# Transformer block with biased attention and a 4-bit quantised gated feed-forward network

A Trainium2 kernel in raw Bass, and a series of changes to it. Each change is traced through the code, then its result is given.

Three blocks run in turn: `project_block` forms q, k and v and quantises the weights, `attend_block` computes attention, and `ffn_block` handles the output projection, norms and feed-forward part. Attention runs 64 steps of 64 ticks. In each tick the PE writes one score tile into a ring of three PSUM banks, ScalarE writes its Exp into one of eight `probs` slots, and the PE later accumulates groups of four slots into `pvbank`. Meanwhile the PE and VectorE work out the row maxima of later steps through the two `mbank` tensors, and the preceding step's context passes through a ring bank to be transposed and normalised. Explicit semaphores order the engines; `exped`, `pv`, `score`, `mslot`, `ctx_copied` and `ctx_norm` count finished work against thresholds derived from the step number.

## The inputs

The reference program's inputs, by name, type and shape:

~~~text
L0_attn_inputs: float32 [4, 2048, 256]
L0_attn_Wq: float32 [256, 256]
L0_attn_bq: float32 [256]
L0_attn_Wk: float32 [256, 256]
L0_attn_bk: float32 [256]
L0_attn_Wv: float32 [256, 256]
L0_attn_bv: float32 [256]
L0_attn_Wo: float32 [256, 256]
L0_attn_bo: float32 [256]
L0_ffn_w_gate: float32 [704, 256]
L0_ffn_w_up: float32 [704, 256]
L0_ffn_w_down: float32 [256, 704]
~~~

## The kernel

This version passes the check below. Parts that the changes do not touch are left out, as marked.

~~~python
import numpy as np
import concourse.bass as bass
from concourse import mybir
from contextlib import ExitStack
B, S, E = 4, 2048, 256
H, D = 16, 16
F = 704
TOK = B * S
P = 128
HG = 4
NG = H // HG
UNITS = B * NG
QC = 512
STEPS = UNITS * (S // QC)
KT = S // P
PARTS = 3
BIAS_ROWS = 2 * PARTS
MAX_ROWS = 2
K_MAX = 6 * D + BIAS_ROWS
K_ALL = K_MAX + MAX_ROWS
ROW = HG * S
CHUNK = 512
CHUNKS = TOK // CHUNK
TILES = TOK // P
EPS = 1e-5
FP4_TIE = 1.0 - 2.0 ** -23
EXP_BITS = 0x7F800000
TICKS = HG * KT
SLOTS = HG * (QC // P) * 2
PER_GROUP = SLOTS // KT
CTX_GROUP, MAXT_GROUP = 2, 14
MAX_GROUPS = 13
EARLY = PER_GROUP * (KT - MAX_GROUPS)
def ring_order():
    order = []
    for g in range(KT):
        if g == CTX_GROUP:
            order.append(("ctx", 0))
        if g == MAXT_GROUP:
            order.append(("maxt", 0))
        order += [("score", HG * g + h) for h in range(HG)]
    return order
RING = ring_order()
RING_AT = {what: n for n, what in enumerate(RING)}
def fp32():
    return mybir.dt.float32
def quantise(nc, dve, x, q, scale, tmp, nb, done, first, before_scale=None, before_q=None):
    ALU, AX = mybir.AluOpType, mybir.AxisListType
    i32 = mybir.dt.int32
    amax, rs, t = tmp
    s_amax, s_scale, s_rs, s_xn, s_a, s_c, s_t, s_q = done
    n = first + 1
    x3 = x.rearrange("p (b w) -> p b w", w=16)
    q3 = q.rearrange("p (b w) -> p b w", w=16)
    nc.vector.tensor_reduce(amax, x3, axis=AX.X, op=ALU.max, apply_absolute_value=True).then_inc(s_amax, 1)
    dve.wait_ge(s_amax, n)
    if before_scale:
        before_scale()
    nc.vector.tensor_scalar(scale, amax, 1.0 / 6.0, 1e-12, ALU.mult, ALU.max).then_inc(s_scale, 1)
    dve.wait_ge(s_scale, n)
    nc.vector.reciprocal(rs, scale).then_inc(s_rs, 1)
    dve.wait_ge(s_rs, n)
    if before_q:
        before_q()
    shape = list(x3.shape)
    nc.vector.scalar_tensor_tensor(q3, x3, FP4_TIE, rs.unsqueeze(2).to_broadcast(shape),
                                   ALU.mult, ALU.mult).then_inc(s_xn, 1)
    dve.wait_ge(s_xn, n)
    nc.vector.tensor_scalar(t.bitcast(i32), q.bitcast(i32), EXP_BITS, None, ALU.bitwise_and).then_inc(s_a, 1)
    dve.wait_ge(s_a, n)
    nc.vector.tensor_scalar(t, t, 1.0, 1.5 * 2.0 ** 22, ALU.max, ALU.mult).then_inc(s_c, 1)
    dve.wait_ge(s_c, n)
    nc.vector.tensor_tensor(q, q, t, ALU.add).then_inc(s_t, 1)
    dve.wait_ge(s_t, n)
    nc.vector.tensor_tensor(q, q, t, ALU.subtract).then_inc(s_q, 1)
def project_block(nc, io, keep, scratch):
    ACT, ALU = mybir.ActivationFunctionType, mybir.AluOpType
    f32, bf16 = fp32(), mybir.dt.bfloat16
    with ExitStack() as ctx:
        sb = lambda n, s, d=f32: ctx.enter_context(nc.sbuf_tensor(n, s, d))
        sem = lambda n: ctx.enter_context(nc.semaphore(n))
# ... lines 82 to 89 left out
        bank = {n: ctx.enter_context(nc.psum_tensor(f"proj_{n}", [P, 2 * CHUNK], f32)) for n in "qkv"}
        tbank = ctx.enter_context(nc.psum_tensor("wt_bank", [P, 2, 512], f32))
# ... lines 92 to 108 left out
        STORES = 16 * 4
# ... lines 110 to 123 left out
        with nc.Block() as block:
            @block.sync
            def _(sp):
# ... lines 127 to 142 left out
                def chunk(v, j, last):
# ... lines 144 to 146 left out
                    for n in "qk":
                        sp.wait_ge(lo[n], 2 * v + j + 1)
                        for m in range(2):
                            for g in range(2):
# ... lines 151 to 164 left out
            def _(pe):
                pe.wait_ge(wloaded, 6 * 16)
                def chunk(v, j, first):
                    c = 2 * v + j
                    pe.wait_ge(x_loaded[j], 16 * v + 16)
# ... lines 170 to 190 left out
                for n, (src, rows, cols, _, after) in enumerate(groups):
                    pe.wait_ge(w_done, after)
                    if n >= 2:
                        pe.wait_ge(wt_evac, n - 1)
                    for i, a in enumerate(src):
                        mm = nc.tensor.transpose(tbank[0:cols, n % 2, i * rows:(i + 1) * rows], a, keep["ident"][0:rows, 0:rows])
                    mm.then_inc(wt_done, 1)
            @block.scalar
            def _(act):
                act.wait_ge(wloaded, 6 * 16)
                nc.scalar.mul(biasq4[:], bias["q"][:], 0.25).then_inc(bias_done, 1)
                act.wait_ge(bias_done, 1)
                use = {"q": (biasq4, 0.25), "k": (bias["k"], 1.0)}
                def chunk(v, j, first):
                    c = 2 * v + j
                    for n in "qk":
                        act.wait_ge(proj[n], c + 1)
                        if not (first and j == 0):
                            act.wait_ge(resid[n], c)
                            act.wait_ge(hi[n], c)
                        for m in range(2):
                            nc.scalar.activation(full[n][:, m, :], bank[n][:, m * CHUNK:(m + 1) * CHUNK], ACT.Identity,
                                                 bias=use[n][0][:, m:m + 1], scale=use[n][1]).then_inc(full_done[n], 1)
                        act.wait_ge(full_done[n], 2 * c + 2)
                        if not first:
                            act.wait_ge(stored[n][j], STORES * v)
                        nc.scalar.copy(parts[n][j][:, 0], full[n][:]).then_inc(hi[n], 1)
                    for n in "qk":
                        act.wait_ge(resid[n], c + 1)
                        nc.scalar.copy(parts[n][j][:, 1], rest[n][:]).then_inc(mid[n], 1)
                for j in range(2):
                    chunk(0, j, True)
                with act.Fori(1, CHUNKS // 2) as v:
                    for j in range(2):
                        chunk(v, j, False)
                for n, (src, rows, cols, out, _) in enumerate(groups):
                    act.wait_ge(wt_done, n + 1)
                    a = tbank[0:cols, n % 2, 0:len(src) * rows]
                    if len(out.shape) == 3:
                        a = a.rearrange("p (c n) -> p c n", n=rows)
                    nc.scalar.copy(out, a).then_inc(wt_evac, 1)
            @block.vector
            def _(dve):
                dve.wait_ge(wloaded, 6 * 16)
                def chunk(v, j, first):
                    c = 2 * v + j
                    for n in "qk":
                        dve.wait_ge(hi[n], c + 1)
                        if not (first and j == 0):
                            dve.wait_ge(lo[n], c)
                        nc.vector.tensor_tensor(rest[n][:], full[n][:], parts[n][j][:, 0], ALU.subtract).then_inc(resid[n], 1)
                    dve.wait_ge(proj["v"], c + 1)
                    nc.vector.tensor_tensor(keep["v"][:, bass.ds(c * 4, 4), :],
                                            bank["v"][:].rearrange("p (t e) -> p t e", e=E),
                                            bv[:].unsqueeze(1).to_broadcast([P, 4, E]), ALU.add).then_inc(v_done, 1)
                    for n in "qk":
                        dve.wait_ge(mid[n], c + 1)
                        nc.vector.tensor_tensor(parts[n][j][:, 2], rest[n][:], parts[n][j][:, 1], ALU.subtract).then_inc(lo[n], 1)
                for j in range(2):
                    chunk(0, j, True)
                with dve.Fori(1, CHUNKS // 2) as v:
                    for j in range(2):
                        chunk(v, j, False)
                dve.wait_ge(ffnw_loaded, 5 * 16)
                for n, (x, rows, nb) in enumerate(slices):
                    q = wq[0:rows, 0:nb * 16]
                    quantise(nc, dve, x, q, wsc[0:rows, 0:nb],
                             (amax[0:rows, 0:nb], wrs[0:rows, 0:nb], wt[0:rows, 0:nb * 16]), nb, q_sems, n,
                             before_scale=(lambda: dve.wait_ge(w_done, n)) if n else None)
                    dve.wait_ge(q_sems[7], n + 1)
                    nc.vector.tensor_tensor(x.rearrange("p (b w) -> p b w", w=16), q.rearrange("p (b w) -> p b w", w=16),
                                            wsc[0:rows, 0:nb].unsqueeze(2).to_broadcast([rows, nb, 16]),
                                            ALU.mult).then_inc(w_done, 1)
def attend_block(nc, io, keep, scratch):
    ACT, ALU, AX = mybir.ActivationFunctionType, mybir.AluOpType, mybir.AxisListType
    f32, bf16 = fp32(), mybir.dt.bfloat16
    QT = QC // P
    with ExitStack() as ctx:
        sb = lambda n, s, d=f32: ctx.enter_context(nc.sbuf_tensor(n, s, d))
        ps = lambda n, s: ctx.enter_context(nc.psum_tensor(n, s, f32))
        sem = lambda n: ctx.enter_context(nc.semaphore(n))
        qst = sb("q_stack", [K_ALL, 2 * ROW], bf16)
        kst = sb("k_stack", [K_ALL, 2 * ROW], bf16)
        vb = [sb(f"v_step{j}", [P, KT, HG, 32]) for j in range(2)]
        probs = sb("probs", [P, 2 * HG, QC])
        ctxT = sb("ctxT", [P, QC])
        ctxn = sb("ctxn", [P, QT, HG * D])
        rden = sb("rden", [P, QT, HG])
        smax = sb("slot_max", [P, SLOTS])
        negm = sb("neg_max", [P, QT, HG])
        mparts = sb("max_parts", [P, QT, 2, HG], bf16)
        mrows = sb("max_rows", [2 * HG, QC], bf16)
        mbank = [ps(f"max_bank{i}", [P, 1024]) for i in range(2)]
        ring = [ps(f"ring{i}", [P, QC]) for i in range(3)]
        pvbank = ps("pv_bank", [P, QC])
        loaded, score, exped = sem("qk_loaded"), sem("score_done"), sem("exp_done")
        mscore, mslot = sem("max_scores_done"), sem("slot_max_done")
        pv, v_ready, ones_ready = sem("pv_done"), sem("v_ready"), sem("ones_ready")
        ctx_copied, ctx_tr, ctx_rden = sem("ctx_copied"), sem("ctx_transposed"), sem("ctx_rden")
        ctx_norm, ctx_stored = sem("ctx_normed"), sem("ctx_stored")
        m_neg, m_hi, m_lo, m_tr = sem("m_neg"), sem("m_hi"), sem("m_lo"), sem("m_transposed")
        m_evac, m_rows = sem("m_evac"), sem("m_rows_loaded")
        v_set = sem("v_set")
        ones = sb("ones", [P, KT, HG, 1])
        CONST_LOADS, UNIT_LOADS = 2 * 16, 10 * 16
        def unit(it):
            return it // 2
        def keys_at(it):
            return (it & 2) * (ROW // 2)
        def queries_at(it):
            return keys_at(it) + (it & 1) * (2 * QC)
        def after(it, j):
            return (it, 1) if j == 0 else (it + 1, 0)
        LAST = STEPS // 2 - 1
        def registers(eng, name, n):
            return [eng.alloc_register(f"{name}{i}") for i in range(n)]
        def held(eng, reg, value, most):
            if isinstance(value, int):
                return value
            eng.reg_mov(reg, value)
            return eng.snap(reg, min_val=0, max_val=most)
        def over_steps(eng, body):
            for j in range(2):
                body(0, j, j == 0, False)
            with eng.Fori(1, LAST) as it:
                for j in range(2):
                    body(it, j, False, False)
            for j in range(2):
                body(LAST, j, False, j == 1)
        with nc.Block() as block:
            @block.sync
            def _(sp):
                for par in range(2):
                    sp.dma_start(kst[6 * D:K_ALL, par * ROW:(par + 1) * ROW], io["krows"]).then_inc(loaded, 16)
                def load(u, par):
                    at = par * ROW
                    qsrc = scratch["q"][bass.ds(u, 1)].rearrange("u p (d h) t -> (u p d) (h t)", h=HG)
                    ksrc = scratch["k"][bass.ds(u, 1)].rearrange("u p (d h) t -> (u p d) (h t)", h=HG)
                    row = 0
                    for n in (3, 2, 1):
                        sp.dma_start(qst[row:row + n * D, bass.ds(at, ROW)], qsrc[0:n * D, :]).then_inc(loaded, 16)
                        row += n * D
                    sp.dma_start(qst[row:row + BIAS_ROWS, bass.ds(at, ROW)],
                                 io["qrows"][bass.ds(u % NG, 1)].rearrange("g r t -> (g r) t")).then_inc(loaded, 16)
                    row = 0
                    for part, n in enumerate((3, 2, 1)):
                        for _ in range(n):
                            sp.dma_start(kst[row:row + D, bass.ds(at, ROW)],
                                         ksrc[part * D:(part + 1) * D, :]).then_inc(loaded, 16)
                            row += D
                def store_max(it, j):
                    sp.wait_ge(m_evac, 2 * it + j + 1)
                    dst = qst[K_MAX:K_ALL, :].rearrange("r (a h t) -> r a h t", a=2, h=HG)
                    dst = dst[:, bass.ds(unit(it) % 2, 1), :, bass.ds(((it % 2) * 2 + j) * QC, QC)]
                    sp.dma_start(dst.rearrange("r a h t -> r (a h) t"), mrows[:, :]).then_inc(m_rows, 16)
                cdst = scratch["ctx"].rearrange("(b c t p) (g e) -> b c g p t e", b=B, c=S // QC, p=P, g=NG)
                def store_ctx(it, j):
                    sp.wait_ge(ctx_norm, 2 * it + j + 1)
                    d = cdst[bass.ds(unit(it) // NG, 1), bass.ds((it % 2) * 2 + j, 1), bass.ds(unit(it) % NG, 1)]
                    sp.dma_start(d.rearrange("b c g p t e -> p (b c g t) e"), ctxn[:]).then_inc(ctx_stored, 16)
                load(0, 0)
                store_max(0, 0)
                def four_steps(u, first, last):
                    if not last:
                        if not first:
                            sp.wait_ge(score, 4 * TICKS * u)
                        load(u + 1, (u + 1) % 2)
                    for i in range(4):
                        it, j = 2 * u + i // 2, i % 2
                        if not (first and i == 0):
                            store_ctx(*((it, 0) if j else (it - 1, 1)))
                        if not (last and i == 3):
                            store_max(*after(it, j))
# ... lines 364 to 367 left out
                store_ctx(LAST, 1)
                sp.wait_ge(ctx_stored, 16 * STEPS)
            @block.gpsimd
            def _(pool):
# ... lines 372 to 375 left out
                def copy(it, j):
                    nc.gpsimd.tensor_tensor(vb[j][:, :, :, D:D + 1], ones[:], ones[:], ALU.mult).then_inc(ones_ready, 1)
                    u = unit(it)
                    src = keep["v"][:, bass.ds((u // NG) * KT, KT), bass.ds((u % NG) * (HG * D), HG * D)]
                    nc.gpsimd.tensor_copy(vb[j][:, :, :, 0:D], src.rearrange("p t (h d) -> p t h d", h=HG)).then_inc(v_ready, 1)
                for j in range(2):
                    copy(0, j)
                with pool.Fori(1, LAST + 1) as it:
                    for j in range(2):
                        pool.wait_ge(pv, KT * (2 * it + j - 1))
                        copy(it, j)
            @block.tensor
            def _(pe):
                def max_slot(b, kb, n):
                    qt, h, half = n // (2 * HG), n // 2 % HG, n % 2
                    kb = kb + (h * S + half * 1024)
                    for i in range(2):
                        mm = nc.tensor.matmul(mbank[n % 2][:, i * 512:(i + 1) * 512],
                                              qst[0:K_MAX, bass.ds(b + (h * S + qt * P), P)],
                                              kst[0:K_MAX, bass.ds(kb + i * 512, 512)], start=True, stop=True)
                    mm.then_inc(mscore, 1)
                def max_transposes(step, bank):
                    pe.wait_ge(m_lo, step + 1)
                    out = ring[bank][:].bitcast(bf16)
                    for t in range(QT):
                        mm = nc.tensor.transpose(out[0:2 * HG, t * P:(t + 1) * P],
                                                 mparts[:, t].rearrange("p a h -> p (a h)"), keep["ident16"][:])
                    mm.then_inc(m_tr, 1)
                def pv_group(exps, step, j, g):
                    pe.wait_ge(exped, exps + HG * (g + 1))
                    if g == 0:
                        pe.wait_ge(ones_ready, step + 1)
                        pe.wait_ge(v_ready, step + 1)
                    for h in range(HG):
                        mm = nc.tensor.matmul(pvbank[32 * h:32 * h + 32, :], vb[j][:, g, h, :],
                                              probs[:, (HG * g + h) % (2 * HG), :], start=g == 0, stop=g == KT - 1)
                    mm.then_inc(pv, 1)
                def ring_free(n, step, exps, first):
                    what, t = RING[n - 3]
                    if n < 3:
                        if first:
                            return
                        step, exps = step - 1, exps - TICKS
                    if what == "score":
                        pe.wait_ge(exped, exps + (t + 1))
                    elif what == "ctx":
                        if not first:
                            pe.wait_ge(ctx_norm, step)
                    else:
                        pe.wait_ge(m_evac, step + 2)
                pe.wait_ge(loaded, CONST_LOADS + UNIT_LOADS)
                for n in range(SLOTS):
                    if n >= 2:
                        pe.wait_ge(mslot, n - 1)
                    max_slot(0, 0, n)
                max_transposes(0, RING_AT["maxt", 0] % 3)
                for n in range(EARLY):
                    pe.wait_ge(mslot, SLOTS + n - 1)
                    max_slot(QC, 0, n)
                regs = registers(pe, "pe_base", 8)
                held_values = [None] * 8
                def step_body(it, j, first, last):
                    if j == 0 or isinstance(it, int):
                        held_values[:] = [
                            held(pe, regs[0], 2 * it, STEPS),
                            held(pe, regs[1], 2 * TICKS * it, TICKS * STEPS),
                            held(pe, regs[2], 2 * SLOTS * it, SLOTS * STEPS),
                            held(pe, regs[3], keys_at(it), ROW),
                            held(pe, regs[4], queries_at(it), ROW + 2 * QC),
                            held(pe, regs[5], keys_at(it + 1), ROW),
                            held(pe, regs[6], queries_at(it + 1), ROW + 2 * QC),
                            held(pe, regs[7], CONST_LOADS + UNIT_LOADS * (unit(it + 1) + 1), UNIT_LOADS * UNITS * 2)]
                    step, exps, slots_done, keys, queries, keys2, queries2, loads = held_values
                    step, exps, slots_done = step + j, exps + TICKS * j, slots_done + SLOTS * j
                    queries, queries2 = queries + QC * j, queries2 + QC * j
                    keys1, queries1 = (keys, queries + QC) if j == 0 else (keys2, queries2 - QC)
                    pe.get_value_cache().nocache = True
                    pe.wait_ge(m_rows, 16 * (step + 1))
                    no_second = isinstance(it, int) and it == LAST
                    for g in range(KT):
                        if g == CTX_GROUP and not first:
                            n = RING_AT["ctx", 0]
                            ring_free(n, step, exps, first)
                            pe.wait_ge(ctx_copied, step)
                            for t in range(QT):
                                mm = nc.tensor.transpose(ring[n % 3][:, t * P:(t + 1) * P],
                                                         ctxT[:, t * P:(t + 1) * P], keep["ident"][:])
                            mm.then_inc(ctx_tr, 1)
                        if g == MAXT_GROUP and not last:
                            n = RING_AT["maxt", 0]
                            ring_free(n, step, exps, first)
                            max_transposes(step + 1, n % 3)
                        if g == MAX_GROUPS and not no_second:
                            pe.wait_ge(loaded, loads)
                        for h in range(HG):
                            t = HG * g + h
                            n = RING_AT["score", t]
                            if not (last and RING[n - 3][0] == "maxt"):
                                ring_free(n, step, exps, first)
                            nc.tensor.matmul(ring[n % 3][:], kst[0:K_ALL, bass.ds(keys + (h * S + g * P), P)],
                                             qst[0:K_ALL, bass.ds(queries + h * S, QC)],
                                             start=True, stop=True).then_inc(score, 1)
                            if h % 2 == 0:
                                slot = EARLY + PER_GROUP * g + h // 2
                                if slot < SLOTS and not last:
                                    pe.wait_ge(mslot, slots_done + (SLOTS + slot - 1))
                                    max_slot(queries1, keys1, slot)
                                elif slot >= SLOTS and not no_second:
                                    pe.wait_ge(mslot, slots_done + (SLOTS + slot - 1))
                                    max_slot(queries2, keys2, slot - SLOTS)
                        if g:
                            if g == 1 and not first:
                                pe.wait_ge(ctx_copied, step)
                            pv_group(exps, step, j, g - 1)
                        elif not first:
                            pv_group(exps - TICKS, step, 1 - j, KT - 1)
                    pe.get_value_cache().nocache = False
                over_steps(pe, step_body)
                pv_group(TICKS * (STEPS - 1), STEPS - 1, 1, KT - 1)
                n = RING_AT["ctx", 0]
                pe.wait_ge(exped, TICKS * STEPS)
                pe.wait_ge(ctx_copied, STEPS)
                for t in range(QT):
                    mm = nc.tensor.transpose(ring[n % 3][:, t * P:(t + 1) * P], ctxT[:, t * P:(t + 1) * P], keep["ident"][:])
                mm.then_inc(ctx_tr, 1)
            @block.scalar
            def _(act):
                def evacuate_max(step):
                    act.wait_ge(m_tr, step + 1)
                    nc.scalar.copy(mrows[:], ring[RING_AT["maxt", 0] % 3][:].bitcast(bf16)[0:2 * HG, 0:QC]).then_inc(m_evac, 1)
                def copy_ctx(step):
                    act.wait_ge(pv, KT * (step + 1))
                    nc.scalar.copy(ctxT[:], pvbank[:]).then_inc(ctx_copied, 1)
                evacuate_max(0)
                regs = registers(act, "act_base", 3)
                def step_body(it, j, first, last):
                    step = held(act, regs[0], 2 * it + j, STEPS)
                    scores = held(act, regs[1], TICKS * (2 * it + j), TICKS * STEPS)
                    groups = held(act, regs[2], KT * (2 * it + j), KT * STEPS)
                    act.get_value_cache().nocache = True
                    for t in range(TICKS):
                        g = t // HG
                        if t % HG == 0 and not (first and g < 2):
                            act.wait_ge(pv, groups + (g - 1))
                        if t == HG and not first:
                            copy_ctx(step - 1)
                        if t == HG * MAXT_GROUP and not last:
                            evacuate_max(step + 1)
                        act.wait_ge(score, scores + (t + 1))
                        nc.scalar.activation(probs[:, t % (2 * HG), :], ring[RING_AT["score", t] % 3][:],
                                             ACT.Exp).then_inc(exped, 1)
                    act.get_value_cache().nocache = False
                over_steps(act, step_body)
                copy_ctx(STEPS - 1)
            @block.vector
            def _(dve):
                def reduce_slot(slots, n):
                    dve.wait_ge(mscore, slots + (n + 1))
                    nc.vector.tensor_reduce(smax[:, n:n + 1], mbank[n % 2][:], axis=AX.X, op=ALU.max).then_inc(mslot, 1)
                def finish_max(slots, step):
                    dve.wait_ge(mslot, slots + SLOTS)
                    if not (isinstance(step, int) and step == 0):
                        dve.wait_ge(m_lo, step)
                    nc.vector.tensor_reduce(negm[:].rearrange("p t h -> p (t h)"), smax[:].rearrange("p (n a) -> p n a", a=2),
                                            axis=AX.X, op=ALU.max, negate=True).then_inc(m_neg, 1)
                    dve.wait_ge(m_neg, step + 1)
                    nc.vector.tensor_copy(mparts[:, :, 0, :], negm[:]).then_inc(m_hi, 1)
                    dve.wait_ge(m_hi, step + 1)
                    nc.vector.tensor_tensor(mparts[:, :, 1, :], negm[:], mparts[:, :, 0, :], ALU.subtract).then_inc(m_lo, 1)
                def norm_ctx(step, first_store):
                    a = ring[RING_AT["ctx", 0] % 3][:].rearrange("p (t h e) -> p t h e", t=QT, h=HG)
                    dve.wait_ge(ctx_tr, step + 1)
                    if not first_store:
                        dve.wait_ge(ctx_stored, 16 * step)
                    nc.vector.reciprocal(rden[:], a[:, :, :, D]).then_inc(ctx_rden, 1)
                    dve.wait_ge(ctx_rden, step + 1)
                    nc.vector.tensor_tensor(ctxn[:].rearrange("p t (h d) -> p t h d", h=HG), a[:, :, :, 0:D],
                                            rden[:].unsqueeze(3).to_broadcast([P, QT, HG, D]), ALU.mult).then_inc(ctx_norm, 1)
                for n in range(SLOTS):
                    reduce_slot(0, n)
                finish_max(0, 0)
                for n in range(EARLY):
                    reduce_slot(SLOTS, n)
                at = EARLY + PER_GROUP * CTX_GROUP
                regs = registers(dve, "dve_base", 2)
                def step_body(it, j, first, last):
                    step = held(dve, regs[0], 2 * it + j, STEPS)
                    slots = held(dve, regs[1], SLOTS * (2 * it + j + 1), SLOTS * STEPS)
                    if last:
                        norm_ctx(step - 1, False)
                        return
                    dve.get_value_cache().nocache = True
                    for n in range(EARLY, SLOTS):
                        if n == at and not first:
                            norm_ctx(step - 1, isinstance(it, int) and step == 1)
                        reduce_slot(slots, n)
                    finish_max(slots, step + 1)
                    if not (isinstance(it, int) and it == LAST):
                        for n in range(EARLY):
                            reduce_slot(slots + SLOTS, n)
                    dve.get_value_cache().nocache = False
                over_steps(dve, step_body)
                norm_ctx(STEPS - 1, False)
def ffn_block(nc, io, keep, scratch):
    ACT, ALU, AX = mybir.ActivationFunctionType, mybir.AluOpType, mybir.AxisListType
    f32 = fp32()
    NB1, NB2 = E // 16, F // 16
    HT = 6
    with ExitStack() as ctx:
        sb = lambda n, s, d=f32: ctx.enter_context(nc.sbuf_tensor(n, s, d))
        ps = lambda n, s: ctx.enter_context(nc.psum_tensor(n, s, f32))
        sem = lambda n: ctx.enter_context(nc.semaphore(n))
        wo = sb("wo", [P, 2, E])
        bo = sb("bo_all", [P, E])
# ... lines 590 to 605 left out
        G = ps("gu_bank", [P, 4, 512])
        HB, TB, OB, DB = ps("h_bank", [P, 512]), ps("t_bank", [P, 512]), ps("o_bank", [P, 512]), ps("d_bank", [P, 512])
# ... lines 608 to 618 left out
        def over_tiles(eng, body):
            for i in range(-1, 4):
                body(i // 4, i % 4)
            with eng.Fori(1, TILES // 4 - 1) as v:
                for j in range(4):
                    body(v, j)
            for i in range(TILES - 4, TILES + 3):
                body(i // 4, i % 4)
        def tile(v, j, off):
            v2, j2 = v + (j + off) // 4, (j + off) % 4
            n = 4 * v2 + j2
            if isinstance(v, int) and not 0 <= n < TILES:
                return None
            return n, v2, j2
        def positive(n):
            return not isinstance(n, int) or n > 0
        with nc.Block() as block:
# ... lines 636 to 639 left out
                def load(t):
                    n, v2, j2 = t
                    for dst, src in ((cx, scratch["ctx"]), (xn, io["x"])):
                        sp.dma_start(dst[:, j2, :], src[bass.ds(n * P, P), :]).then_inc(in_loaded[j2], 16)
                for n in range(4):
                    load((n, 0, n))
                def body(v, j):
                    here, ahead, done = tile(v, j, 0), tile(v, j, 4), tile(v, j, -3)
                    if here and ahead:
                        sp.wait_ge(s["c_tr"], here[0] + 1)
                        sp.wait_ge(s["xb_done"], here[0] + 1)
                        load(ahead)
                    if done:
                        n, v2, j2 = done
                        sp.wait_ge(s["out_done"], n + 1)
                        sp.dma_start(io["out"][bass.ds(n * P, P), :], ot[:, j2 % 2, :]).then_inc(out_stored[j2 % 2], 16)
# ... lines 656 to 659 left out
            def _(pool):
# ... lines 661 to 664 left out
                def rsqrt(i, n):
                    pool.wait_ge(s[f"ag{i + 1}"], n + 1)
                    nc.gpsimd.tensor_tensor(ve[i][:], mv[i][:, 1:2], eps[:], ALU.add).then_inc(s[f"ve{i + 1}"], 1)
                    pool.wait_ge(s[f"ve{i + 1}"], n + 1)
                    nc.gpsimd.tensor_tensor(rstd[i][:], ve[i][:], mhalf[:], ALU.pow).then_inc(s[f"rstd{i + 1}"], 1)
                def scale(out, q, sc, nb):
                    return nc.gpsimd.tensor_tensor(out[:].rearrange("p (b w) -> p b w", w=16), q[:].rearrange("p (b w) -> p b w", w=16),
                                                   sc[:].unsqueeze(2).to_broadcast([P, nb, 16]), ALU.mult)
# ... lines 673 to 758 left out
            @block.scalar
            def _(act):
                def body(v, j):
                    if t := tile(v, j, 1):
                        act.wait_ge(s["c_tr"], t[0] + 1)
                        nc.scalar.copy(cT[:], HB[:, 0:2 * P]).then_inc(s["cT_done"], 1)
                    if t := tile(v, j, -1):
                        act.wait_ge(s["x_tr"], t[0] + 1)
                        nc.scalar.copy(xqT[:], TB[:, 0:2 * P]).then_inc(s["xqT_done"], 1)
                        act.wait_ge(s["gu"], t[0] + 1)
                        nc.scalar.activation(sg[:], G[:, 0:2, 0:F // 2], ACT.Silu).then_inc(s["silu"], 1)
                    if t := tile(v, j, -2):
                        act.wait_ge(s["ha_tr"], t[0] + 1)
                        nc.scalar.copy(hqT[:, 0:3 * P], HB[:, 0:3 * P]).then_inc(s["ha_done"], 1)
                        act.wait_ge(s["hb_tr"], t[0] + 1)
                        nc.scalar.copy(hqT[:, 3 * P:5 * P], TB[:, 0:2 * P]).then_inc(s["hb_half"], 1)
                        nc.scalar.copy(hqT[0:64, 5 * P:6 * P], TB[0:64, 2 * P:3 * P]).then_inc(s["hb_done"], 1)
# ... lines 776 to 778 left out
            def _(dve):
                def body(v, j):
                    here, gate, done = tile(v, j, 0), tile(v, j, -1), tile(v, j, -3)
                    def stats(i, src, n):
                        dve.wait_ge(s["y1" if i == 0 else "z1"], n + 1)
                        nc.vector.bn_stats(st[i][:], src[:]).then_inc(s[f"st{i + 1}"], 1)
                        dve.wait_ge(s[f"st{i + 1}"], n + 1)
                    def aggregate(i):
                        nc.vector.bn_aggr(mv[i][:], st[i][:]).then_inc(s[f"ag{i + 1}"], 1)
# ... lines 788 to 805 left out
                    if here:
# ... lines 807 to 811 left out
                        dve.wait_ge(s["x1_done"], n + 1)
                        free = (lambda: dve.wait_ge(s["xq_done"], n)) if positive(n) else None
                        quantise(nc, dve, x1[:, j2, :], q1[:], sc1[:], (am1[:], rs1[:], t1[:]), NB1, s_q1, n, before_scale=free)
                    if done:
# ... lines 816 to 820 left out
                    if gate:
# ... lines 822 to 824 left out
                        dve.wait_ge(s["h_done"], n + 1)
                        free = (lambda: dve.wait_ge(s["hq_done"], n)) if positive(n) else None
                        quantise(nc, dve, h[:], q2[:], sc2[:], (am2[:], rs2[:], t2[:]), NB2, s_q2, n, before_scale=free)
                over_tiles(dve, body)
def build(nc, io):
    f32, bf16 = fp32(), mybir.dt.bfloat16
    scratch = {
        "q": nc.dram_tensor("q_parts", (UNITS, PARTS, D * HG, S), bf16, kind="Internal").ap(),
        "k": nc.dram_tensor("k_parts", (UNITS, PARTS, D * HG, S), bf16, kind="Internal").ap(),
        "ctx": nc.dram_tensor("context", (TOK, E), f32, kind="Internal").ap(),
    }
    with ExitStack() as ctx:
        sb = lambda n, s, d=f32: ctx.enter_context(nc.sbuf_tensor(n, s, d))
        keep = {"ident": sb("ident", [P, P]), "ident16": sb("ident16", [P, P], bf16),
                "gu": sb("gate_up_T", [P, 2, 2, F]), "down": sb("down_T", [P, 6, E])}
        with ExitStack() as vctx:
            keep["v"] = vctx.enter_context(nc.sbuf_tensor("v_all", [P, TOK // P, E], f32))
# ... lines 842 to 844 left out
def bfloat16_bits(x):
    u = np.ascontiguousarray(x, np.float32).view(np.uint32)
    return ((u + 0x7FFF + ((u >> 16) & 1)) >> 16).astype(np.uint16)
# ... lines 848 to 862 left out
def kernel(**inputs):
# ... lines 864 to 876 left out
    io = {n: nc.dram_tensor(f"in_{n}", v.shape, mybir.dt.from_np(v.dtype), kind="ExternalInput").ap()
# ... lines 878 to 880 left out
    io["out"] = nc.dram_tensor("out", (TOK, E), fp32(), kind="ExternalOutput").ap()
# ... lines 882 to 885 left out
~~~

## The check

Each version is built for the chip and then run in the instruction-level simulator with its race detector on. The run must end, and the outputs must be finite and agree with the reference within bounds. A version can fail by a data race (a PSUM bank conflict among them), a semaphore race, a deadlock, NaN or inf, wrong values, a read of memory that it has not written, or a refusal by the build. The simulator fills memory that was never written with NaN and refuses most reads of bytes that still belong to an earlier tile.

## Change 1, to the kernel above

~~~diff
--- before.py
+++ after.py
@@ -295,10 +295,8 @@
         CONST_LOADS, UNIT_LOADS = 2 * 16, 10 * 16
         def unit(it):
             return it // 2
-        def keys_at(it):
-            return (it & 2) * (ROW // 2)
-        def queries_at(it):
-            return keys_at(it) + (it & 1) * (2 * QC)
+        def base(it, j):
+            return (unit(it) % 2) * ROW + ((it % 2) * 2 + j) * QC
         def after(it, j):
             return (it, 1) if j == 0 else (it + 1, 0)
         LAST = STEPS // 2 - 1
@@ -431,24 +429,20 @@
                 max_transposes(0, RING_AT["maxt", 0] % 3)
                 for n in range(EARLY):
                     pe.wait_ge(mslot, SLOTS + n - 1)
-                    max_slot(QC, 0, n)
-                regs = registers(pe, "pe_base", 8)
-                held_values = [None] * 8
+                    max_slot(base(0, 1), 0, n)
+                regs = registers(pe, "pe_base", 10)
                 def step_body(it, j, first, last):
-                    if j == 0 or isinstance(it, int):
-                        held_values[:] = [
-                            held(pe, regs[0], 2 * it, STEPS),
-                            held(pe, regs[1], 2 * TICKS * it, TICKS * STEPS),
-                            held(pe, regs[2], 2 * SLOTS * it, SLOTS * STEPS),
-                            held(pe, regs[3], keys_at(it), ROW),
-                            held(pe, regs[4], queries_at(it), ROW + 2 * QC),
-                            held(pe, regs[5], keys_at(it + 1), ROW),
-                            held(pe, regs[6], queries_at(it + 1), ROW + 2 * QC),
-                            held(pe, regs[7], CONST_LOADS + UNIT_LOADS * (unit(it + 1) + 1), UNIT_LOADS * UNITS * 2)]
-                    step, exps, slots_done, keys, queries, keys2, queries2, loads = held_values
-                    step, exps, slots_done = step + j, exps + TICKS * j, slots_done + SLOTS * j
-                    queries, queries2 = queries + QC * j, queries2 + QC * j
-                    keys1, queries1 = (keys, queries + QC) if j == 0 else (keys2, queries2 - QC)
+                    nit, nj = after(it, j)
+                    step = held(pe, regs[0], 2 * it + j, STEPS)
+                    keys = held(pe, regs[1], (unit(it) % 2) * ROW, ROW)
+                    queries = held(pe, regs[2], base(it, j), ROW + S - QC)
+                    exps = held(pe, regs[3], TICKS * (2 * it + j), TICKS * STEPS)
+                    slots_done = held(pe, regs[4], SLOTS * (2 * it + j), SLOTS * STEPS)
+                    keys1 = held(pe, regs[5], (unit(nit) % 2) * ROW, ROW)
+                    queries1 = held(pe, regs[6], base(nit, nj), ROW + S - QC)
+                    keys2 = held(pe, regs[7], (unit(it + 1) % 2) * ROW, ROW)
+                    queries2 = held(pe, regs[8], base(it + 1, j), ROW + S - QC)
+                    loads = held(pe, regs[9], CONST_LOADS + UNIT_LOADS * (unit(it + 1) + 1), UNIT_LOADS * UNITS * 2)
                     pe.get_value_cache().nocache = True
                     pe.wait_ge(m_rows, 16 * (step + 1))
                     no_second = isinstance(it, int) and it == LAST
@@ -517,7 +511,10 @@
                         g = t // HG
                         if t % HG == 0 and not (first and g < 2):
                             act.wait_ge(pv, groups + (g - 1))
-                        if t == HG and not first:
+                        act.wait_ge(score, scores + (t + 1))
+                        nc.scalar.activation(probs[:, t % (2 * HG), :], ring[RING_AT["score", t] % 3][:],
+                                             ACT.Exp).then_inc(exped, 1)
+                        if t == HG + 1 and not first:
                             copy_ctx(step - 1)
                         if t == HG * MAXT_GROUP and not last:
                             evacuate_max(step + 1)
@@ -566,9 +563,9 @@
                         return
                     dve.get_value_cache().nocache = True
                     for n in range(EARLY, SLOTS):
+                        reduce_slot(slots, n)
                         if n == at and not first:
                             norm_ctx(step - 1, isinstance(it, int) and step == 1)
-                        reduce_slot(slots, n)
                     finish_max(slots, step + 1)
                     if not (isinstance(it, int) and it == LAST):
                         for n in range(EARLY):
~~~

The change recomputes the PE addresses and counts per step in ten registers, with `base` for the queries, adds an Exp and its `score` wait above `copy_ctx` while keeping the later pair, and places `norm_ctx` after `reduce_slot`. Two things are to be checked: whether `exped` rises by exactly the `TICKS` per step that `ring_free` and `pv_group` count, and whether `reduce_slot` at `at` can finish before `norm_ctx` releases the ring.

Each pass of `for t in range(TICKS)` issues two Exps, each with `.then_inc(exped, 1)`, so a step raises `exped` by 128 while `exps` advances by 64. In step 0 at `t` = 0 the guard `not (first and g < 2)` skips the `pv` wait, and neither `copy_ctx` nor `evacuate_max` is called. Both Exps wait for `score` at 1 and write `probs[:, 0, :]` from `ring[0]`. The second wait is already met, and ScalarE waits for no `exped` between them. The Trainium skill's ScalarE page says back-to-back ACTIVATEs overlap, so issue order does not complete the first write. The race detector meets two unordered writes of `probs`.

The doubled count is a second fault: `ring_free` for score 4 wants `exped` at 2, meaning tick 1, and tick 0 alone supplies it. It needs those increments, so it follows the double write.

`at` is 10. `max_slot` 10 is issued at `g` = 2, `h` = 0; the wait on `ctx_norm` belongs to score 10, at `h` = 2. `reduce_slot` can finish first, so that place holds.

Verdict: it fails with a data race.

Result: the version failed with a data race.

~~~text
RaceCondition: Single-core race (core 0)
WRITE(probs) without proper synchronization with prior op WRITE(probs) which is Activation instruction #145, but this WRITE is only synchronized with Activation instructions through #144.
Prior Instruction I-6583 : ACT Activation wait:S[score_done]>=1 out=[dt.float32@probs_set:[[4096, 128], [1, 512]]] in=[dt.float32@ring0_set:[[512, 128], [1, 512]], 0, 1, 0] func=ActivationFunctionType.Exp  update:S[exp_done]++1
Current Instruction I-6585 : ACT Activation wait:S[score_done]>=1 out=[dt.float32@probs_set:[[4096, 128], [1, 512]]] in=[dt.float32@ring0_set:[[512, 128], [1, 512]], 0, 1, 0] func=ActivationFunctionType.Exp  update:S[exp_done]++1
~~~

## Change 2, to the kernel above

~~~diff
--- before.py
+++ after.py
@@ -517,7 +517,10 @@
                         g = t // HG
                         if t % HG == 0 and not (first and g < 2):
                             act.wait_ge(pv, groups + (g - 1))
-                        if t == HG and not first:
+                        act.wait_ge(score, scores + (t + 1))
+                        nc.scalar.activation(probs[:, t % (2 * HG), :], ring[RING_AT["score", t] % 3][:],
+                                             ACT.Exp).then_inc(exped, 1)
+                        if t == HG + 1 and not first:
                             copy_ctx(step - 1)
                         if t == HG * MAXT_GROUP and not last:
                             evacuate_max(step + 1)
~~~

The change adds a `score` wait and an Exp into `probs` ahead of the `copy_ctx` and `evacuate_max` calls, keeps the existing pair after them, and shifts `copy_ctx` to tick `HG + 1`. Two things are to be checked: whether each `exped` count reached means that the tick it stands for is complete, and whether every Exp reads its `ring` bank before the PE refills it.

After tick `t` of step 0 `exped` stands at 2(t + 1), because both Exps of a tick carry `.then_inc(exped, 1)`. `pv_group` for group 0 waits for `exped` at 4, meaning ticks 0 to 3; ticks 0 and 1 alone bring that count, with slots 2 and 3 of `probs` still to be written. A count reached therefore does not stand for its tick.

The two Exps of tick 0 also share their target. Both wait for `score` at 1, both write `probs[:, 0, :]`, and with `first` set and `t` = 0 only the second `score` wait, already met, stands between them. The Trainium skill's ScalarE page has back-to-back ACTIVATEs overlapping, so the second write is not ordered behind the first. The race detector stops at this pair on `probs`.

For the ring, score 3 reuses `ring[0]` and `ring_free` asks for `exped` at 1. The first Exp of tick 0 supplies that while the second still has `ring[0]` to read. This fault needs a finished Exp and so comes after the double write.

Verdict: it fails with a data race.

Result: the version failed with a data race.

~~~text
RaceCondition: Single-core race (core 0)
WRITE(probs) without proper synchronization with prior op WRITE(probs) which is Activation instruction #145, but this WRITE is only synchronized with Activation instructions through #144.
Prior Instruction I-6573 : ACT Activation wait:S[score_done]>=1 out=[dt.float32@probs_set:[[4096, 128], [1, 512]]] in=[dt.float32@ring0_set:[[512, 128], [1, 512]], 0, 1, 0] func=ActivationFunctionType.Exp  update:S[exp_done]++1
Current Instruction I-6575 : ACT Activation wait:S[score_done]>=1 out=[dt.float32@probs_set:[[4096, 128], [1, 512]]] in=[dt.float32@ring0_set:[[512, 128], [1, 512]], 0, 1, 0] func=ActivationFunctionType.Exp  update:S[exp_done]++1
~~~

## Change 3, to the kernel above

~~~diff
--- before.py
+++ after.py
@@ -516,15 +516,14 @@
                     for t in range(TICKS):
                         g = t // HG
                         if t % HG == 0 and not (first and g < 2):
-                            act.wait_ge(pv, groups + (g - 1))
-                        if t == HG and not first:
+                            act.wait_ge(pv, KT * step + g - 1)
+                        act.wait_ge(score, TICKS * step + t + 1)
+                        nc.scalar.activation(probs[:, t % (2 * HG), :], ring[RING_AT["score", t] % 3][:],
+                                             ACT.Exp).then_inc(exped, 1)
+                        if t == HG + 1 and not first:
                             copy_ctx(step - 1)
                         if t == HG * MAXT_GROUP and not last:
                             evacuate_max(step + 1)
-                        act.wait_ge(score, scores + (t + 1))
-                        nc.scalar.activation(probs[:, t % (2 * HG), :], ring[RING_AT["score", t] % 3][:],
-                                             ACT.Exp).then_inc(exped, 1)
-                    act.get_value_cache().nocache = False
                 over_steps(act, step_body)
                 copy_ctx(STEPS - 1)
             @block.vector
~~~

The change moves each Exp ahead of `copy_ctx` and `evacuate_max`, shifts `copy_ctx` to tick `HG + 1`, derives the `pv` and `score` thresholds from `step`, and drops the reset of `nocache`. Two things are to be checked: whether those thresholds stay correct in every step with `nocache` left set, and whether `copy_ctx` can still finish before the PE needs `ctx_copied` to proceed.

`step` is `2 * it + j`, so `KT * step + g - 1` has the value of `groups + (g - 1)`, and `TICKS * step + t + 1` that of `scores + (t + 1)`. In the peeled iterations these are Python integers. Inside `Fori`, `held` rewrites the register and takes the value with `eng.snap` at the start of every step. By its name `nocache` stops cached values from being reused, so leaving it set cannot make one stale. The thresholds hold in all 64 steps.

In a step after the first, the PE issues scores 0 to 3, the preceding step's last `pv_group`, then scores 4 to 7, and only then waits for `ctx_copied` at `g == 1`. Score 7 needs `exped` at `exps` + 5, which tick 4 gives. `copy_ctx` follows tick 5, whose score precedes the PE's wait, and its threshold `KT * step` on `pv` was already met at `t` = 4. No circle closes.

`evacuate_max` now follows tick 56; score 56 is issued before score 58, which waits for `m_evac`.

Verdict: it passes the check.

Result: the version passed the check.
